# A change to a kernel

A Trainium2 kernel in raw Bass. Each change is traced through the code before it is run; then its result is given, and at the end why.

## The inputs

From the reference program:

~~~python
kernel_name = 'mk_hybrid_d1_jaxref_r4_cbfbf7'
_drawn_inputs = setup_inputs
def setup_inputs(seed: int=0):
    np.random.seed(seed)
    _w = jnp.asarray
    def _L0_attn_a_setup():
        import jax, jax.numpy as jnp
        import numpy as np
        D_MODEL = 256
        N_HEAD = 16
        SEQ = 512
        BATCH = 2
        key = jax.random.key(seed)
        x = jax.random.normal(key, (BATCH, SEQ, D_MODEL), dtype=jnp.float32)
        return {'x': x}
    _L0_attn_a_in = _L0_attn_a_setup()
    def _L0_attn_b_setup():
        import jax, jax.numpy as jnp
        import numpy as np
        B, S, D = (4, 512, 256)
        GAMMA = 1.0
        key = jax.random.key(seed)
        ks = jax.random.split(key, 9)
        scale = 1.0 / np.sqrt(D)
        return {'x': jax.random.normal(ks[0], (B, S, D), dtype=jnp.float32), 'Wq': jax.random.normal(ks[1], (D, D), dtype=jnp.float32) * scale, 'bq': jax.random.normal(ks[2], (D,), dtype=jnp.float32) * 0.01, 'Wk': jax.random.normal(ks[3], (D, D), dtype=jnp.float32) * scale, 'bk': jax.random.normal(ks[4], (D,), dtype=jnp.float32) * 0.01, 'Wv': jax.random.normal(ks[5], (D, D), dtype=jnp.float32) * scale, 'bv': jax.random.normal(ks[6], (D,), dtype=jnp.float32) * 0.01, 'Wo': jax.random.normal(ks[7], (D, D), dtype=jnp.float32) * scale, 'bo': jax.random.normal(ks[8], (D,), dtype=jnp.float32) * 0.01}
    _L0_attn_b_in = _L0_attn_b_setup()
    def _L0_ffn_setup():
        import jax, jax.numpy as jnp
        import numpy as np
        B, T, D, F_FF, E, K = (8, 512, 256, 1024, 8, 2)
        key = jax.random.key(seed)
        ks = jax.random.split(key, 6)
        s = 1.0 / np.sqrt(D)
        return {'x': jax.random.normal(ks[0], (B, T, D), jnp.float32), 'Wr': jax.random.normal(ks[1], (D, E), jnp.float32) * s, 'W1': jax.random.normal(ks[2], (E, D, F_FF), jnp.float32) * s, 'b1': jax.random.normal(ks[3], (E, F_FF), jnp.float32) * 0.01, 'W2': jax.random.normal(ks[4], (E, F_FF, D), jnp.float32) * (1.0 / np.sqrt(F_FF)), 'b2': jax.random.normal(ks[5], (E, D), jnp.float32) * 0.01}
    _L0_ffn_in = _L0_ffn_setup()
    _d = {'L0_attn_a_x': _L0_attn_a_in['x'], 'L0_attn_b_Wq': _L0_attn_b_in['Wq'], 'L0_attn_b_bq': _L0_attn_b_in['bq'], 'L0_attn_b_Wk': _L0_attn_b_in['Wk'], 'L0_attn_b_bk': _L0_attn_b_in['bk'], 'L0_attn_b_Wv': _L0_attn_b_in['Wv'], 'L0_attn_b_bv': _L0_attn_b_in['bv'], 'L0_attn_b_Wo': _L0_attn_b_in['Wo'], 'L0_attn_b_bo': _L0_attn_b_in['bo'], 'L0_ffn_Wr': _L0_ffn_in['Wr'], 'L0_ffn_W1': _L0_ffn_in['W1'], 'L0_ffn_b1': _L0_ffn_in['b1'], 'L0_ffn_W2': _L0_ffn_in['W2'], 'L0_ffn_b2': _L0_ffn_in['b2']}
    _x0 = _d['L0_attn_a_x']
    _d['L0_attn_a_x'] = jax.random.normal(jax.random.fold_in(jax.random.key(seed), 1), (2, 2048, 256), dtype=_x0.dtype)
    del _x0
    return _d
def setup_inputs(seed=0):
    import zlib
    import numpy as np
    out = dict(_drawn_inputs(seed))
    spreads = {}
    factors = {'L0_attn_b_bv': 7.633, 'L0_attn_b_bo': 8.0, 'L0_ffn_b1': 8.0, 'L0_ffn_b2': 6.736}
    for name, (base, spread) in spreads.items():
        noise = np.random.default_rng([zlib.crc32(name.encode()), seed]).standard_normal(out[name].shape)
        drawn = base * np.exp(spread * noise) if base else spread * noise
        out[name] = jnp.asarray(drawn.astype(out[name].dtype))
    for name, factor in factors.items():
        out[name] = (out[name] * factor).astype(out[name].dtype)
    return out
~~~

## The kernel

This version passes the check below. Parts that the changes do not touch are left out, as marked.

~~~python
from contextlib import ExitStack
import numpy as np
import concourse.bass as bass
from concourse import mybir
F32 = mybir.dt.float32
F32R = mybir.dt.float32r
F16 = mybir.dt.float16
U32 = mybir.dt.uint32
I32 = mybir.dt.int32
ALU = mybir.AluOpType
ACT = mybir.ActivationFunctionType
AX = mybir.AxisListType
P = 128
EPS = 1e-5
NB, S, D = 2, 2048, 256
TILES = S // P
CHUNK = 512
CHUNKS = S // CHUNK
TPC = CHUNK // P
KD = D // P
HEADS, HD = 16, 16
PAIRS = HEADS // 2
GROUPS = HEADS // 4
E, F = 8, 1024
FT = F // P
TOPK = 2
class Program:
# ... lines 28 to 36 left out
        sb = self.sb(ctx)
        self.x = sb("x", [P, NB * TILES, D], F32)
        self.ident = sb("ident", [P, P], F32)
# ... lines 40 to 57 left out
    def sb(self, ctx):
        return lambda name, shape, dt: ctx.enter_context(self.nc.sbuf_tensor(name, shape, dt))
    def ps(self, ctx):
        return lambda name, shape, dt: ctx.enter_context(self.nc.psum_tensor(name, shape, dt))
    def sems(self, stage, *names):
        made = [self.nc.alloc_semaphore(name=f"{stage}_{n}") for n in names]
        self.stage_sems.setdefault(stage, []).extend(made)
        return made
# ... lines 66 to 70 left out
        sb = pr.sb(ctx)
        self.pr = pr
# ... lines 73 to 79 left out
        pr = self.pr
# ... lines 81 to 85 left out
class Norm:
    CHAIN = 11
    def __init__(self, pr, st, b):
        self.pr, self.b, self.parts = pr, b, 0
        self.s_stats, self.s_aggr, self.s_chain = pr.sems(st, f"stats{b}", f"aggr{b}", f"newton{b}")
    def stats(self, dve, t):
        dve.bn_stats(self.pr.stats[:, t, :], self.pr.x[:, self.b * TILES + t, :]).then_inc(self.s_stats, 1)
    def guess(self, dve, first=0, end=TILES):
        pr, b, self.cut = self.pr, self.b, slice(first, end)
# ... lines 95 to 101 left out
        dve.tensor_scalar(v, pr.mv[:, b, self.cut, 1], EPS, None, ALU.add).then_inc(self.s_chain, 1)
# ... lines 103 to 105 left out
    def newton(self, dve, i):
        pr, done = self.pr, self.done + 3 * i
# ... lines 108 to 113 left out
        dve.scalar_tensor_tensor(out=y, in0=c, scalar=1.5, in1=y, op0=ALU.add, op1=ALU.mult).then_inc(self.s_chain, 1)
        if i == 2:
            dve.wait_ge(self.s_chain, self.CHAIN * self.parts)
    def rest(self, dve, first=0, end=TILES):
# ... lines 118 to 124 left out
class Routing:
    def __init__(self, pr, st, b, bank):
        self.pr, self.b, self.bank = pr, b, bank
        (self.s_shift, self.s_shifts, self.s_gathered, self.s_sum, self.s_pooled, self.s_logit, self.s_logits, self.s_best,
         self.s_chosen) = pr.sems(st, f"shift{b}", f"shifts{b}", f"gathered{b}", f"sum{b}", f"pooled{b}", f"logit{b}",
                                  f"logits{b}", f"best{b}", f"chosen{b}")
    def shift(self, dve):
        pr, b = self.pr, self.b
# ... lines 133 to 135 left out
        dve.tensor_reduce(out=pr.shift_sum[:], in_=pr.shift[:], axis=AX.X, op=ALU.add).then_inc(self.s_shifts, 1)
    def gather(self, dve, t):
        pr, b = self.pr, self.b
        xt, rstd = pr.x[:, b * TILES + t, :], pr.rstd[:, b, t:t + 1]
        if t == 0:
            dve.wait_ge(self.s_shifts, 1)
            dve.tensor_scalar(pr.gathered[:], xt, rstd, pr.shift_sum[:], ALU.mult, ALU.add).then_inc(self.s_gathered, 1)
# ... lines 143 to 146 left out
    def sums(self, pe):
        pe.wait_ge(self.s_gathered, TILES)
        for k in range(KD):
            mm = pe.matmul(self.bank[:, k:k + 1], self.pr.gathered[:, k * P:(k + 1) * P], self.pr.ones[:, 0:1], start=True, stop=True)
        mm.then_inc(self.s_sum, 1)
# ... lines 152 to 154 left out
    def products(self, pe):
        pe.wait_ge(self.s_pooled, 1)
        pe.wait_ge(self.pr.s_wr, 16)
        for k in range(KD):
            mm = pe.matmul(self.bank[0:1, 0:E], self.pr.pooled[:, k:k + 1], self.pr.wr[:, k, :], start=(k == 0), stop=(k == KD - 1))
        mm.then_inc(self.s_logit, 1)
    def choose(self, dve):
        pr, b = self.pr, self.b
# ... lines 163 to 169 left out
def load_batch(pr, sp, b):
    for c in range(CHUNKS):
        sp.dma_start(pr.x[:, b * TILES + c * TPC:b * TILES + (c + 1) * TPC, :],
                     pr.x_d[b, c * CHUNK:(c + 1) * CHUNK, :].rearrange("(t p) d -> p t d", p=P)).then_inc(pr.s_x[b][c], 16)
def setup(pr):
    nc = pr.nc
    s_zero, s_made = pr.sems("setup", "zero", "made")
    with ExitStack() as ctx:
# ... lines 178 to 182 left out
        def _(pool):
            pool.memset(pr.ident[:], 0.0).then_inc(s_zero, 1)
# ... lines 185 to 190 left out
def head_attention(pr, distance_inputs, cols, weights, mix):
    nc, x = pr.nc, pr.x
    GH = 4
    GD = GH * HD
    NG = NB * GROUPS
    with ExitStack() as ctx:
        sb, ps = pr.sb(ctx), pr.ps(ctx)
# ... lines 198 to 202 left out
        UR, SR = 8, 3
        probs = sb("a_probs", [P, UR, 2, CHUNK], F32)
        osb = sb("a_osb", [P, 2, CHUNK], F32)
        rden = sb("a_rden", [P, TPC, GH], F32)
# ... lines 207 to 213 left out
        (s_ones, s_xn, s_hi, s_lo_m, s_lo_f, s_tmov, s_tfix, s_emov, s_efix, s_scores, s_exp, s_mask, s_pv, s_ocopy,
         s_oturn, s_rden, s_onorm, s_added) = pr.sems(
# ... lines 216 to 233 left out
        for G, c, kind, kt in steps:
# ... lines 235 to 248 left out
        with nc.Block() as block:
# ... lines 250 to 258 left out
            def _(dve):
# ... lines 260 to 263 left out
                def split(job):
                    G, cc = divmod(job, CHUNKS)
                    b, g = divmod(G, GROUPS)
                    if cc == 0 and G >= 2:
                        dve.wait_ge(s_pv, output_end[CHUNKS * (G - 1) - 1])
# ... lines 269 to 275 left out
                    dve.wait_ge(s_xn, TPC * (job + 1))
# ... lines 277 to 310 left out
                for i, (G, c) in enumerate(outputs):
# ... lines 312 to 344 left out
                    if i in STATS_AT:
                        dve.wait_ge(s_added, CHUNKS * GROUPS)
# ... lines 347 to 353 left out
                    dve.wait_ge(s_pv, output_end[i])
# ... lines 355 to 357 left out
                    dve.reciprocal(rden[:], o[:, :, :, HD]).then_inc(s_rden, 1)
                    dve.wait_ge(s_rden, i + 1)
# ... lines 360 to 364 left out
                    dve.tensor_tensor(xv, xv, onorm[:], ALU.add).then_inc(s_added, 1)
# ... lines 366 to 370 left out
            def _(act):
                for u in range(len(units)):
# ... lines 373 to 375 left out
                    if u >= UR:
                        act.wait_ge(s_pv, units[u - UR][0] + 1)
# ... lines 378 to 406 left out
            def _(pe):
                turns = [0, 0]
                routed = []
                def spare_free():
                    sides, outs = turns
# ... lines 412 to 414 left out
                    if outs:
                        pe.wait_ge(s_added, outs)
# ... lines 417 to 419 left out
                def last_group(at):
# ... lines 421 to 431 left out
                    elif at == 18:
                        weights.product(pe, spare[:, 1, :], 1)
                        routed.append((weights.s_vo32, 1))
                    elif at == 20:
                        spare_free()
                        weights.bias(pe, spare[:, 1, :])
                        routed.append((weights.s_bias, 1))
                    elif at in (26, 28):
                        spare_free()
                        cols.turn(pe, (at - 26) // 2, spare[:, 0, :])
                        routed.append((cols.s_lo, (at - 26) // 2 + 1))
                    elif at == 30:
                        spare_free()
                        mix.spread(pe, 0, spare[:, 0, :])
                        routed.append((mix.s_gates, 1))
                    elif at == 32:
                        spare_free()
                        mix.turn_biases(pe, 0, spare[:, 0, :])
                        routed.append((mix.s_bcol, 1))
                def turn(job, side):
# ... lines 452 to 457 left out
                    for t in range(TPC):
                        for r in range(GH // 2):
                            mm = pe.transpose(turned(job, side)[:, (r * TPC + t) * P:(r * TPC + t + 1) * P],
                                              split[:, job % 2, t, 2 * r:2 * r + 2].rearrange("p a i j e -> p (a i j e)"),
                                              pr.ident16[:])
                    mm.then_inc(turned_job, 1)
                    turns[0] += 1
                def turn_out(i):
                    spare_free()
                    pe.wait_ge(s_ocopy, i + 1)
                    for t in range(TPC):
                        mm = pe.transpose(spare[:, i % 2, t * P:(t + 1) * P], osb[:, i % 2, t * P:(t + 1) * P], pr.ident[:])
                    mm.then_inc(s_oturn, 1)
                    turns[1] += 1
                def products(n):
                    G, c, kind, kt = steps[n]
                    i = CHUNKS * G + c
                    if kt == 0 and kind in ("full", "first"):
# ... lines 476 to 478 left out
                    for tile, skip, w, unit_of, col_of in pieces[kind]:
                        for j in range(GH):
                            u, col = first_unit[n] + unit_of[j // 2], col_of[j // 2]
                            mm = pe.matmul(spare[32 * j:32 * j + 32, i % 2, skip:skip + w], values[:, G % 2, kt + tile, j, :],
                                           probs[:, u % UR, j % 2, col:col + w], start=(kt == 0 and kind in ("full", "first")),
                                           stop=(kind == "last"), skip_group_check=True)
                    mm.then_inc(s_pv, 1)
# ... lines 486 to 490 left out
                for n, (G, c, kind, kt) in enumerate(steps):
                    if kt == 0 and kind in ("full", "first"):
                        pe.wait_ge(s_emov, CHUNKS * G + c + 1)
                        pe.wait_ge(s_efix, CHUNKS * G + c + 1)
                    for u in range(first_unit[n], first_unit[n + 1]):
                        if u >= SR:
                            pe.wait_ge(s_exp, u - SR + 1)
                        for tile, skip, w, unit_of, col_of in pieces[kind]:
                            q0, k0 = c * CHUNK + skip, (kt + tile) * P
                            for a in range(2):
                                if first_unit[n] + unit_of[a] != u:
                                    continue
                                for h in range(2):
                                    head = slice(64 * h, 64 * h + 64)
                                    mm = pe.matmul(scores[:, 2 * (u % SR) + h, col_of[a]:col_of[a] + w], fixed[head, G % 2, a, k0:k0 + P],
                                                   moving[head, G % 2, a, q0:q0 + w], start=True, stop=True)
                        mm.then_inc(s_scores, 1)
# ... lines 508 to 512 left out
                    if turned_outputs and n == output_end[turned_outputs - 1] + LAG + 2:
                        if turned_outputs - 1 == MEAN_AT:
                            spare_free()
                            routing.sums(pe)
                            routed.append((routing.s_pooled, 1))
                        if turned_outputs - 1 == CHOOSE_AT:
                            spare_free()
                            routing.products(pe)
                            routed.append((routing.s_logits, 1))
# ... lines 522 to 526 left out
                    if n % GS in TURN_AT and G + 1 < NG:
                        job, side = TURN_AT[n % GS]
                        turn(CHUNKS * (G + 1) + job, side)
                    if G == NG - 1:
# ... lines 531 to 535 left out
class Columns:
    RING = 4
    def __init__(self, pr, ctx):
        sb = pr.sb(ctx)
        self.pr = pr
        self.xn = sb("c_xn", [P, self.RING, D], F32)
        self.hi = sb("c_xhi", [P, KD, self.RING * 2 * P], F32R)
        self.lo = sb("c_xlo", [P, KD, self.RING * 2 * P], F32R)
        self.s_xn, self.s_turn, self.s_hi, self.s_lo = pr.sems("cols", "xn", "turn", "xhi", "xlo")
    def at(self, u):
        return slice((u % self.RING) * 2 * P, (u % self.RING + 1) * 2 * P)
    def chunk(self, u):
        return slice((u % self.RING) * 2 * P, (u % self.RING) * 2 * P + CHUNK)
    def norm(self, dve, u):
        pr = self.pr
# ... lines 551 to 556 left out
    def turn(self, pe, u, bank):
        pe.wait_ge(self.s_xn, 2 * u + 2)
        out = bank.rearrange("p (k n) -> p k n", k=KD)
        for i in range(2):
            for k in range(KD):
                mm = pe.transpose(out[:, k, i * P:(i + 1) * P], self.xn[:, (2 * u + i) % self.RING, k * P:(k + 1) * P], self.pr.ident[:])
        mm.then_inc(self.s_turn, 1)
    def high(self, act, u, bank):
        act.wait_ge(self.s_turn, u + 1)
        act.activation(self.hi[:, :, self.at(u)], bank.rearrange("p (k n) -> p k n", k=KD), ACT.Copy).then_inc(self.s_hi, 1)
    def high_vector(self, dve, u, bank):
        dve.wait_ge(self.s_turn, u + 1)
        dve.tensor_copy(self.hi[:, :, self.at(u)], bank.rearrange("p (k n) -> p k n", k=KD)).then_inc(self.s_hi, 1)
    def low(self, dve, u, bank):
# ... lines 571 to 580 stand in the diff
    WP = 16
    PIECES = [(0, 0, 1), (0, 1, 2), (0, 2, 4), (1, 0, 2), (1, 2, 4)]
    def __init__(self, pr, layer, ctx, cols):
        self.pr, self.layer, self.cols, self.st = pr, layer, cols, f"f{layer}"
        self.early = {}
        self.base = layer * NB * TILES
        sb, st = pr.sb(ctx), self.st
        BR = self.BR = TOPK * (FT + KD)
# ... lines 589 to 593 left out
        (self.s_tanh, self.s_gate, self.s_spread, self.s_gates, self.s_b2w, self.s_bturn, self.s_bcol, self.s_braw) = pr.sems(
            st, "tanh", "gate", "spread", "gates", "b2w", "bturn", "bcol", "braw")
        self.s_wh, self.s_wl, self.s_h, self.s_gelu, self.s_hh, self.s_hl, self.s_used, self.s_y = pr.sems(
            st, "wh", "wl", "h", "gelu", "hh", "hl", "used", "y")
        self.s_rturned, self.s_added = pr.sems(st, "result_turned", "result_added")
        self.s_raw = [pr.sems(st, f"raw1_{e}_{first}", f"raw2_{e}_{first}") for e, first, end in self.PIECES]
    def place_raw(self, ctx):
        sb = self.pr.sb(ctx)
        self.raw1 = sb(f"{self.st}_raw1", [P, TOPK, KD, F], F32)
        self.raw2 = sb(f"{self.st}_raw2", [P, TOPK, FT, D], F32)
# ... lines 604 to 610 left out
    def arrived(self, i):
        e, k, w = i // 8, i % 8 // 2, i % 2
        return self.s_raw[[e == pe and first <= k < end for pe, first, end in self.PIECES].index(True)][w]
# ... lines 614 to 618 left out
        pr, brow = self.pr, self.brow
# ... lines 620 to 625 left out
    def load_weights(self, sp, q, chosen, pieces):
        pr = self.pr
        for at in pieces:
            e, first, end = self.PIECES[at]
            n, units = chosen[e], slice(256 * first, 256 * end)
            if q >= 1:
                sp.wait_ge(self.s_wl, self.WP * (q - 1) + 8 * e + 2 * end)
            if q == 0 and (e, first) in self.early:
                to1, to2 = self.early[e, first]
            else:
                to1, to2 = self.raw1[:, e, :, units], self.raw2[:, e, 2 * first:2 * end, :]
# ... lines 637 to 645 left out
    def gate(self, dve, q):
        dve.wait_ge(self.s_tanh, 2 * (q + 1))
        dve.tensor_scalar(self.gate_row[0:1, 4:6], self.gate_row[0:1, 2:4], 0.5, 0.5, ALU.mult, ALU.add).then_inc(self.s_gate, 1)
# ... lines 649 to 654 left out
    def turn_biases(self, pe, q, bank):
        pe.wait_ge(self.s_braw, 4 * 16 * (q + 1))
        pe.transpose(bank[:, 0:self.BR], self.brow[:], self.pr.ident[0:self.BR, 0:self.BR]).then_inc(self.s_bturn, 1)
    def biases(self, dve, q, bank):
# ... lines 659 to 666 left out
        dve.scalar_tensor_tensor(out=b2w[:, q, 1, :], in0=bcol[:, q, o + KD:o + 2 * KD], scalar=gates[:, q, 1:2],
                                 in1=b2w[:, q, 0, :], op0=ALU.mult, op1=ALU.add).then_inc(self.s_b2w, 1)
def mixture(mix, loaded, last_layer):
    pr, cols, st, base = mix.pr, mix.cols, mix.st, mix.base
    nc, x = pr.nc, pr.x
    CS, BS, WP = mix.CS, mix.BS, mix.WP
    with ExitStack() as ctx:
        sb, ps = pr.sb(ctx), pr.ps(ctx)
        w1h = sb(f"{st}_w1h", [P, TOPK, KD, F], F32R)
        w1l = sb(f"{st}_w1l", [P, TOPK, KD, F], F32R)
        w2h = sb(f"{st}_w2h", [P, TOPK, FT, D], F32R)
        w2l = sb(f"{st}_w2l", [P, TOPK, FT, D], F32R)
        HR, LAG = 4, 3
        gel = sb(f"{st}_gelu", [P, HR, CHUNK], F32)
        hh = sb(f"{st}_hh", [P, HR, CHUNK], F32R)
        hl = sb(f"{st}_hl", [P, HR, CHUNK], F32R)
        ysb = sb(f"{st}_y", [P, KD, CHUNK], F32)
        hps = ps(f"{st}_h", [P, 2, CHUNK], F32)
        yps = ps(f"{st}_ypsum", [P, 2 * KD, CHUNK], F32)
        misc = ps(f"{st}_misc", [P, CHUNK], F32)
        side = ps(f"{st}_side", [P, CHUNK], F32)
        norms = {b: Norm(pr, st, b) for b in range(NB)}
        routing = Routing(pr, st, 1, side)
        s_wh, s_wl, s_h, s_gelu, s_hh, s_hl, s_used, s_y = (mix.s_wh, mix.s_wl, mix.s_h, mix.s_gelu, mix.s_hh, mix.s_hl,
                                                            mix.s_used, mix.s_y)
        s_rturned, s_added = mix.s_rturned, mix.s_added
# ... lines 693 to 699 left out
        def beside(n):
# ... lines 701 to 704 left out
            if not (last_layer and last_batch and c == CHUNKS - 1):
                for f, i in {7: 0, 10: 1}.items():
                    if f <= a <= f + 2:
                        work.append((("norm", "turn", "low")[a - f], base + (TILES // 2) * q + 2 * (c + 1) + i))
            if not last_batch:
                if at < 16:
                    work.append(("stats", (1, at)))
                if at == 16:
                    work.append(("norms", 1))
                if 17 <= at < 17 + TILES:
                    work.append(("gather", at - 17))
# ... lines 716 to 718 left out
                if 56 <= at:
                    work.append(("weights", (q + 1, at - 56)))
# ... lines 721 to 729 left out
        with nc.Block() as block:
            @block.sync
            def _(sp):
# ... lines 733 to 737 left out
                if last_layer:
                    for chunk in range(NB * CHUNKS):
                        b, c = divmod(chunk, CHUNKS)
                        sp.wait_ge(s_added, (TPC // 2) * (chunk + 1))
                        sp.dma_start(pr.out_d[b, c * CHUNK:(c + 1) * CHUNK, :].rearrange("(t p) d -> p t d", p=P),
                                     x[:, chunk * TPC:(chunk + 1) * TPC, :]).then_inc(pr.s_out, 16)
                    sp.wait_ge(pr.s_out, 16 * NB * CHUNKS)
            @block.tensor
            def _(pe):
                side_reads = []
                def side_free(s_read, count):
                    for s_last, last in side_reads:
                        pe.wait_ge(s_last, last)
# ... lines 751 to 767 left out
                def up(n):
# ... lines 769 to 776 left out
                    for k in range(KD):
                        mm = split_product(pe, hps[:, n % 2, :], w1h[:, e, k, j * P:(j + 1) * P], w1l[:, e, k, j * P:(j + 1) * P],
                                           cols.hi[:, k, cols.chunk(u)], cols.lo[:, k, cols.chunk(u)], k == 0, k == KD - 1)
                    mm.then_inc(s_h, 1)
                def down(n):
# ... lines 782 to 785 left out
                    if e == 0 and j == 0 and chunk >= 2:
                        pe.wait_ge(s_y, KD * (chunk - 1))
                    pe.wait_ge(s_hl, n + 1)
                    for k in range(KD):
                        mm = split_product(pe, yps[:, KD * (chunk % 2) + k, :], w2h[:, e, j, k * P:(k + 1) * P],
                                           w2l[:, e, j, k * P:(k + 1) * P], hh[:, n % HR, :], hl[:, n % HR, :],
                                           e == 0 and j == 0, e == TOPK - 1 and j == FT - 1)
                    mm.then_inc(s_used, 1)
                def turn_result(chunk, half):
                    n = chunk * (TPC // 2) + half
                    pe.wait_ge(s_y, KD * (chunk + 1))
                    if n >= 1:
                        pe.wait_ge(s_added, n)
                    for t in range(2):
                        for k in range(KD):
                            token = (2 * half + t) * P
                            mm = pe.transpose(misc[:, (t * KD + k) * P:(t * KD + k + 1) * P], ysb[:, k, token:token + P], pr.ident[:])
                    mm.then_inc(s_rturned, 1)
# ... lines 804 to 817 left out
            def _(act):
                def do(kind, what):
# ... lines 820 to 823 left out
                    elif kind == "weights":
                        q, i = what
                        act.wait_ge(mix.arrived(i), 16 * (q + 1))
                        if q >= 1:
                            last = (q - 1) * BS + (CHUNKS - 1) * CS + FT * (i // 8) + 2 * (i % 8 // 2) + 2
                            act.wait_ge((s_h, s_used)[i % 2], last)
                        act.activation(halves(i)[0], mix.raw(q, i), ACT.Copy).then_inc(s_wh, 1)
# ... lines 831 to 843 left out
            def _(dve):
# ... lines 845 to 872 left out
                def result(chunk):
                    q = chunk // CHUNKS
                    dve.wait_ge(s_used, (chunk + 1) * CS)
                    dve.wait_ge(mix.s_b2w, 2 * (q + 1))
                    if chunk >= 1:
                        dve.wait_ge(s_rturned, (TPC // 2) * chunk)
                    for k in range(KD):
                        dve.tensor_scalar(ysb[:, k, :], yps[:, KD * (chunk % 2) + k, :], mix.b2w[:, q, 1, k:k + 1], None, ALU.add)\
                           .then_inc(s_y, 1)
                def add_result(chunk, half):
                    dve.wait_ge(s_rturned, chunk * (TPC // 2) + half + 1)
                    xv = x[:, chunk * TPC + 2 * half:chunk * TPC + 2 * half + 2, :]
                    dve.tensor_tensor(xv, xv, misc[:].rearrange("p (t d) -> p t d", t=2), ALU.add).then_inc(s_added, 1)
                for i in range(AHEAD):
                    do("weights", (0, i))
                for n, (q, c, e, j) in enumerate(steps):
# ... lines 889 to 899 left out
                    if chunk >= 1 and at == 3:
                        result(chunk - 1)
                    if chunk >= 1 and at in (5, 6):
                        add_result(chunk - 1, at - 5)
                    for work in beside(n):
                        do(*work)
                result(NB * CHUNKS - 1)
                for half in range(2):
                    add_result(NB * CHUNKS - 1, half)
class DistanceWeights:
    def __init__(self, pr, ctx, inputs):
        sb = pr.sb(ctx)
        self.pr, self.inputs, self.sums, self.squares = pr, inputs, inputs.sums, inputs.squares
        self.hi, self.lo = {}, {}
        for name in ("q", "k", "vo"):
            self.hi[name] = sb(f"w{name}_hi", [P, KD, D], F32R)
            self.lo[name] = sb(f"w{name}_lo", [P, KD, D], F32R)
        self.raw = dict(inputs.raw, vo=inputs.raw["v"])
        (self.s_cols, self.s_bias_b, self.s_wide, self.s_vturn, self.s_vcol, self.s_vo, self.s_vo32, self.s_hi, self.s_lo, self.s_bvo,
         self.s_bias) = pr.sems("dw", "cols", "bias_b", "wide", "vturn", "vcol", "vo", "vo32", "hi", "lo", "bvo", "bias")
    def place_scratch(self, ctx):
        sb = self.pr.sb(ctx)
        self.vcol = sb("wv_turned", [P, KD, D], F32)
        self.bv_wide = sb("bv_wide", [P, KD, P], F32)
    def turn_biases(self, pe, bank):
        pe.wait_ge(self.pr.s_db, 4 * 16)
        pe.transpose(bank[:, 0:3 * KD], self.inputs.bias_rows[:], self.pr.ident[0:3 * KD, 0:3 * KD]).then_inc(self.s_cols, 1)
# ... lines 927 to 932 left out
    def turn_values(self, pe, bank):
        pe.wait_ge(self.pr.s_dw, 4 * 16)
        out = bank.rearrange("p (k n) -> p k n", k=KD)
        for r in range(KD):
            for k in range(KD):
                mm = pe.transpose(out[:, k, r * P:(r + 1) * P], self.raw["v"][:, r, k * P:(k + 1) * P], self.pr.ident[:])
        mm.then_inc(self.s_vturn, 1)
# ... lines 940 to 942 left out
    def product(self, pe, bank, r):
        pe.wait_ge(self.s_vcol, 1)
        for k in range(KD):
            mm = pe.matmul(bank[:, r * D:(r + 1) * D], self.vcol[:, k, r * P:(r + 1) * P], self.raw["o"][:, k, :],
                           start=(k == 0), stop=(k == KD - 1))
        mm.then_inc(self.s_vo, 1)
# ... lines 949 to 959 left out
    def bias(self, pe, bank):
        pe.wait_ge(self.s_wide, KD)
        for k in range(KD):
            pe.matmul(bank[:, 0:D], self.bv_wide[:, k, :], self.raw["o"][:, k, :], start=(k == 0), stop=False)
        pe.matmul(bank[:, 0:D], self.pr.ones[0:1, :], self.inputs.bo_row, start=False, stop=True).then_inc(self.s_bvo, 1)
    def read_bias(self, dve, bank):
        dve.wait_ge(self.s_bvo, 1)
        dve.tensor_copy(self.pr.bvo[:], bank[:, 0:D]).then_inc(self.s_bias, 1)
def distance_attention(pr, w, cols, mix):
    nc, x = pr.nc, pr.x
    NG = NB * CHUNKS
    STEPS = NG * TILES
    LAG = 3
    with ExitStack() as ctx:
        sb, ps = pr.sb(ctx), pr.ps(ctx)
        QR, DR, R = 3, 2, 3
        BASE = NB * TILES // 2
        khi = sb("d_khi", [P, KD, S], F32R)
        klo = sb("d_klo", [P, KD, S], F32R)
        qhi = sb("d_qhi", [P, KD, QR * CHUNK], F32R)
        qlo = sb("d_qlo", [P, KD, QR * CHUNK], F32R)
        vhi = sb("d_vhi", [P, TILES, D], F32R)
        vlo = sb("d_vlo", [P, TILES, D], F32R)
        qsq = sb("d_qsq", [P, QR, CHUNK], F32)
        nksq = sb("d_nksq", [P, NB, TILES], F32)
        dist = sb("d_dist", [P, DR, CHUNK], F32)
        score = sb("d_score", [P, 2, CHUNK], F32)
        p32 = sb("d_p32", [P, R, CHUNK], F32)
# ... lines 988 to 994 stand in the diff
        misc = ps("d_misc", [P, CHUNK], F32)
# ... lines 996 to 1003 stand in the diff
        tasks = [("q", 0), ("k", 0), ("k", 1), ("q", 1), ("k", 2), ("k", 3), ("q", 2), ("q", 3),
                 ("k", 4), ("q", 4), ("k", 5), ("q", 5), ("k", 6), ("q", 6), ("k", 7), ("q", 7)]
        task = {t: i for i, t in enumerate(tasks)}
        AT = {0: [("lengths", 1), ("project", 2, 0)],
              1: [("values", 1), ("project", 2, 1), ("norm", 4)],
              2: [("values", 2), ("lengths", 2), ("project", 3, 0), ("norm", 5)],
              3: [("turn", 4), ("project", 3, 1)],
# ... lines 1011 to 1058 left out
        BANKS = {0: 0, 7: 0, 14: 2, 15: 0}
# ... lines 1060 to 1063 left out
        def project_out(i, m):
            kind, g = tasks[i]
            if kind == "k":
                c = g % CHUNKS
                return khi[:, m, c * CHUNK:(c + 1) * CHUNK], klo[:, m, c * CHUNK:(c + 1) * CHUNK]
            c = g % QR
            return qhi[:, m, c * CHUNK:(c + 1) * CHUNK], qlo[:, m, c * CHUNK:(c + 1) * CHUNK]
        def square(i):
            return w.sums if i == 1 else w.squares
        def step(n):
            chunk, kt = divmod(n, TILES)
            return chunk, kt, chunk // CHUNKS, chunk % CHUNKS == 0
        def summed(n):
            return (TILES - 1) * (n // TILES) + max(n % TILES, 1)
        with nc.Block() as block:
# ... lines 1079 to 1085 left out
            def _(pe):
                turn_read, misc_read = [], []
                def free(reads):
                    for s_read, count in reads:
                        pe.wait_ge(s_read, count)
                    reads.clear()
                def turn(p):
                    bank = turn_bank("turn", p)
                    if p != 2:
                        free(turn_read)
                        turn_read.append((cols.s_lo, BASE + p + 1))
                    cols.turn(pe, BASE + p, bank)
                def values(p):
                    bank = turn_bank("values", p)
                    if p >= 1:
                        free(turn_read)
                        turn_read.append((s_vlo, p + 1))
                    pe.wait_ge(cols.s_lo, BASE + p + 1)
                    for t in range(2):
                        first = cols.at(BASE + p).start + t * P
                        for k in range(KD):
                            mm = split_product(pe, bank[:, t * D:(t + 1) * D], cols.hi[:, k, first:first + P], cols.lo[:, k, first:first + P],
                                               w.hi["vo"][:, k, :], w.lo["vo"][:, k, :], k == 0, k == KD - 1)
                    mm.then_inc(s_v, 1)
                def project(i, m):
# ... lines 1111 to 1117 stand in the diff
                    for k in range(KD):
                        mm = split_product(pe, outs[:, BANKS[i] + m, :], w.hi[kind][:, k, m * P:(m + 1) * P],
                                           w.lo[kind][:, k, m * P:(m + 1) * P], cols.hi[:, k, tokens],
                                           cols.lo[:, k, tokens], k == 0, k == KD - 1)
                    mm.then_inc(s_p, 1)
                def lengths(i):
                    kind, g = tasks[i]
                    free(misc_read)
                    misc_read.append((s_lenc, i + 1))
                    pe.wait_ge(s_sqsum, i + 1)
                    if kind == "q":
                        mm = pe.matmul(misc[:], pr.ones[:], square(i)[:, 0, :], start=True, stop=True)
                    else:
                        for t in range(TPC):
                            mm = pe.matmul(misc[:, t:t + 1], square(i)[:, 0, t * P:(t + 1) * P], pr.ones[:, 0:1], start=True, stop=True)
                    mm.then_inc(s_len, 1)
                def scores(n):
                    chunk, kt, b, first = step(n)
# ... lines 1136 to 1139 left out
                    else:
                        pe.wait_ge(s_dist, n - 1)
                    if kt == 0:
                        pe.wait_ge(s_lo, KD * (task["q", chunk] + 1))
                    if first and kt % TPC == 0:
                        pe.wait_ge(s_lo, KD * (task["k", chunk + kt // TPC] + 1))
                    q = slice((chunk % QR) * CHUNK, (chunk % QR + 1) * CHUNK)
                    for k in range(KD):
                        mm = split_product(pe, banks[:, n % 2, :], khi[:, k, kt * P:(kt + 1) * P], klo[:, k, kt * P:(kt + 1) * P],
                                           qhi[:, k, q], qlo[:, k, q], k == 0, k == KD - 1)
                    mm.then_inc(s_qk, 1)
# ... lines 1151 to 1167 stand in the diff
                    misc_read.append((s_rden, chunk + 1))
                    pe.wait_ge(s_acc, (TILES - 1) * (chunk + 1))
# ... lines 1170 to 1184 stand in the diff
                    mix.spread(pe, 0, misc)
                def turn_biases():
                    free(misc_read)
                    misc_read.append((mix.s_bcol, 1))
                    mix.turn_biases(pe, 0, misc)
                do = {"turn": turn, "values": values, "project": project, "lengths": lengths, "spread": spread,
                      "turn_biases": turn_biases}
# ... lines 1192 to 1195 left out
                project(1, 1)
                lengths(0)
                turn(3)
                values(0)
                for n in range(STEPS + LAG):
                    if n < STEPS:
                        scores(n)
# ... lines 1203 to 1212 stand in the diff
                        routing.sums(pe)
                    if (chunk, at) == (7, 1):
                        free(misc_read)
                        misc_read.append((routing.s_logits, 1))
                        routing.products(pe)
                    for kind, *what in AT.get(n, ()):
# ... lines 1219 to 1226 stand in the diff
                    cols.high(act, BASE + p, turn_bank("turn", p))
                def values_high(p):
                    act.wait_ge(s_v, p + 1)
                    t = 2 * (p % (TILES // 2))
                    act.activation(vhi[:, t:t + 2, :], turn_bank("values", p).rearrange("p (t d) -> p t d", t=2), ACT.Copy)\
                       .then_inc(s_vhi, 1)
                def project_high(i, m):
# ... lines 1234 to 1237 left out
                    act.activation(project_out(i, m)[0], outs[:, BANKS[i] + m, :], ACT.Identity, bias=bias).then_inc(s_hi, 1)
                    if i >= 2 and m == 0:
                        act.wait_ge(s_len, 1 if i == 2 else i)
                    act.activation(square(i)[:, m, :], outs[:, BANKS[i] + m, :], ACT.Square, bias=bias).then_inc(s_sq, 1)
                def second(n):
                    act.wait_ge(s_score, n + 1)
                    if n >= R:
# ... lines 1245 to 1256 stand in the diff
                project_high(0, 0)
                project_high(0, 1)
                high(2)
                project_high(1, 0)
                project_high(1, 1)
                high(3)
                values_high(0)
                for n in range(STEPS):
                    chunk, kt, b, first = step(n)
                    act.wait_ge(s_dist, n + 1)
                    if first and kt % TPC == 0:
                        act.wait_ge(s_lenc, task["k", chunk + kt // TPC] + 1)
                    if n >= 2:
                        act.wait_ge(s_p32, n - 1)
                    act.activation(score[:, n % 2, :], dist[:, n % DR, :], ACT.Exp, scale=-1.0,
# ... lines 1272 to 1284 stand in the diff
                def add_bias(p):
                    for t in (2 * p, 2 * p + 1):
                        pool.wait_ge(cols.s_xn, 2 * BASE + t + 1)
                        pool.tensor_tensor(x[:, t, :], x[:, t, :], pr.bvo[:], ALU.add).then_inc(s_xb, 1)
                def add_squares(i):
                    pool.wait_ge(s_sq, KD * (i + 1))
                    first, second = square(i)[:, 0, :], square(i)[:, 1, :]
                    pool.tensor_tensor(first, first, second, ALU.add).then_inc(s_sqsum, 1)
                def accumulate(n):
                    chunk, kt = divmod(n, TILES)
                    if kt == 0:
                        return
                    pool.wait_ge(s_p32, n + 1)
                    acc = psum_acc[:, chunk % 2, :]
                    if kt == 1:
                        if chunk == 0:
                            pool.wait_ge(s_len, 2)
                        if chunk >= 2:
                            pool.wait_ge(s_den, chunk - 1)
                        pool.tensor_tensor(acc, p32[:, (n - 1) % R, :], p32[:, n % R, :], ALU.add).then_inc(s_acc, 1)
                    else:
                        pool.wait_ge(s_acc, added[0])
                        pool.tensor_tensor(acc, acc, p32[:, n % R, :], ALU.add).then_inc(s_acc, 1)
                    added[0] += 1
# ... lines 1309 to 1322 left out
            def _(dve):
# ... lines 1324 to 1327 left out
                def values_low(p):
                    dve.wait_ge(s_vhi, p + 1)
                    t = 2 * (p % (TILES // 2))
                    dve.tensor_tensor(vlo[:, t:t + 2, :], turn_bank("values", p).rearrange("p (t d) -> p t d", t=2),
                                      vhi[:, t:t + 2, :].bitcast(F32), ALU.subtract).then_inc(s_vlo, 1)
                def project_low(i, m):
# ... lines 1334 to 1338 left out
                    dve.scalar_tensor_tensor(out=lo, in0=outs[:, BANKS[i] + m, :], scalar=pr.bias_b[:, 0 if kind == "q" else 1, m:m + 1],
                                             in1=hi.bitcast(F32), op0=ALU.add, op1=ALU.subtract).then_inc(s_lo, 1)
                def read_lengths(i):
                    kind, g = tasks[i]
                    dve.wait_ge(s_len, i + 1)
                    if kind == "q":
                        dve.tensor_copy(qsq[:, g % QR, :], misc[:]).then_inc(s_lenc, 1)
                    else:
                        b, c = divmod(g, CHUNKS)
                        dve.tensor_scalar(nksq[:, b, c * TPC:(c + 1) * TPC], misc[:, 0:TPC], -1.0, None, ALU.mult).then_inc(s_lenc, 1)
                def halves(n):
                    dve.wait_ge(s_p32, n + 1)
                    if n >= R:
                        dve.wait_ge(s_pv, n - R + 1)
                    dve.tensor_copy(phi[:, n % R, :], p32[:, n % R, :]).then_inc(s_phi, 1)
                    dve.wait_ge(s_phi, n + 1)
                    dve.tensor_tensor(plo[:, n % R, :], p32[:, n % R, :], phi[:, n % R, :].bitcast(F32), ALU.subtract)\
                       .then_inc(s_plo, 1)
                def denominators(chunk):
# ... lines 1358 to 1369 stand in the diff
                def gate():
                    mix.gate(dve, 0)
                def gates():
                    mix.gates(dve, 0, misc)
                def biases():
                    mix.biases(dve, 0, misc)
                do = {"turn": low, "values": values_low, "project": project_low, "lengths": read_lengths, "norm": norm,
                      "gate": gate, "spread": gates, "turn_biases": biases}
# ... lines 1378 to 1387 left out
                for n in range(STEPS + 2):
                    if n < STEPS:
                        chunk, kt, b, first = step(n)
                        dve.wait_ge(s_qk, n + 1)
                        if n >= DR:
                            dve.wait_ge(s_score, n - DR + 1)
                        if kt == 0:
                            dve.wait_ge(s_lenc, task["q", chunk] + 1)
                        dve.scalar_tensor_tensor(out=dist[:, n % DR, :], in0=banks[:, n % 2, :], scalar=-2.0,
                                                 in1=qsq[:, chunk % QR, :], op0=ALU.mult, op1=ALU.add).then_inc(s_dist, 1)
# ... lines 1398 to 1407 stand in the diff
                        second_norm.guess(dve)
                    if 14 + TILES <= n < 17 + TILES:
                        second_norm.newton(dve, n - 14 - TILES)
                    at = n - STEPS // NB
                    if 12 <= at < 12 + TILES // 2:
                        if at == 12:
                            dve.wait_ge(s_added, 2 * CHUNKS)
                        next_norm.stats(dve, 2 * (at - 12))
                        next_norm.stats(dve, 2 * (at - 12) + 1)
                    if at == 20:
                        next_norm.guess(dve)
                    if 21 <= at < 24:
                        next_norm.newton(dve, at - 21)
                    if at == 24:
                        routing.shift(dve)
                    if 25 <= at < 25 + TILES:
                        routing.gather(dve, at - 25)
                    if at == 48:
                        routing.mean(dve)
                    if at == 50:
                        routing.choose(dve)
                    for kind, *what in AT.get(n, ()):
                        if kind in do:
                            do[kind](*what)
                denominators(NG - 1)
                for half in range(2):
                    add_result(NG - 1, half)
def hybrid_block(nc, *args):
    with ExitStack() as ctx:
        pr = Program(nc, ctx, args)
        inputs = DistanceInputs(pr, ctx)
# ... lines 1439 to 1451 left out
        early = pr.sb(ctx)("early", [P, 2, CHUNK], F32)
# ... lines 1453 to 1462 left out
def kernel(**inputs):
# ... lines 1464 to 1467 left out
    for name in _INS:
        a = np.ascontiguousarray(inputs[name])
        arrays[f"in_{name}"] = a
        args.append(nc.dram_tensor(f"in_{name}", a.shape, mybir.dt.from_np(a.dtype), kind="ExternalInput").ap())
    args.append(nc.dram_tensor("out_0", (NB, S, D), F32, kind="ExternalOutput").ap())
# ... lines 1473 to 1475 left out
~~~

## The check

Each version is built for the chip and then run in the instruction-level simulator with its race detector on. The run must end, and the outputs must be finite and agree with the reference within bounds. A version can fail by a data race, a semaphore race, a deadlock, NaN or inf, wrong values, a read of memory that it has not written, or a refusal by the build. The simulator fills memory that was never written with NaN and refuses most reads of bytes that still belong to an earlier tile. The race detector takes semaphore waits and drains, with what follows from them, as order. Queue order serves between TensorE's matmuls and transposes, except in the row-tile case below; on another engine it does not order a compute instruction's write after an earlier compute instruction's read, whatever the distance. It also counts as data races, when nothing orders them, two engines on one PSUM bank and 32-partition quadrant, reads included; two matmuls from different row tiles of one tiling mode into one bank and quadrant; and two Pool instructions in which different Q7 cores both read or both write the same 16 partitions, the cores being counted from each operand's start partition. A wait on an engine's compute instruction covers its earlier compute instructions. Most reads of SBUF or PSUM bytes last written under another tensor's name are refused, padding included.

## Change 1, to the kernel above

~~~diff
--- before.py
+++ after.py
@@ -571,10 +571,10 @@
         dve.wait_ge(self.s_hi, u + 1)
         dve.tensor_tensor(self.lo[:, :, self.at(u)], bank.rearrange("p (k n) -> p k n", k=KD), self.hi[:, :, self.at(u)].bitcast(F32),
                           ALU.subtract).then_inc(self.s_lo, 1)
-def split_product(pe, out, fixed_hi, fixed_lo, moving_hi, moving_lo, first, last):
-    pe.matmul(out, fixed_hi, moving_hi, start=first, stop=False)
-    pe.matmul(out, fixed_hi, moving_lo, start=False, stop=False)
-    return pe.matmul(out, fixed_lo, moving_hi, start=False, stop=last)
+def split_product(pe, out, fixed_hi, fixed_lo, moving_hi, moving_lo, first, last, shared=False):
+    pe.matmul(out, fixed_hi, moving_hi, start=first, stop=False, skip_group_check=shared)
+    pe.matmul(out, fixed_hi, moving_lo, start=False, stop=False, skip_group_check=shared)
+    return pe.matmul(out, fixed_lo, moving_hi, start=False, stop=last, skip_group_check=shared)
 class Mixture:
     CS = TOPK * FT
     BS = CHUNKS * CS
@@ -988,7 +988,6 @@
         phi = sb("d_phi", [P, R, CHUNK], F32R)
         plo = sb("d_plo", [P, R, CHUNK], F32R)
         rden = sb("d_rden", [P, 2, TPC], F32)
-        ysb = sb("d_y", [P, KD, CHUNK], F32)
         psum_acc = w.sums
         banks = ps("d_banks", [P, 2, CHUNK], F32)
         turns = ps("d_turns", [P, CHUNK], F32)
@@ -996,8 +995,8 @@
         outs = ps("d_outs", [P, 2 * KD, CHUNK], F32)
         s_xb, s_v, s_vhi, s_vlo, s_p, s_hi, s_sq, s_lo, s_sqsum, s_len, s_lenc = pr.sems(
             "d", "xb", "v", "vhi", "vlo", "p", "hi", "sq", "lo", "sqsum", "len", "lenc")
-        (s_qk, s_dist, s_score, s_p32, s_phi, s_plo, s_acc, s_pv, s_den, s_rden, s_y, s_rturned, s_added) = pr.sems(
-            "d", "qk", "dist", "score", "prob", "probhi", "problo", "acc", "pv", "den", "rden", "y", "rturned", "added")
+        (s_qk, s_dist, s_score, s_p32, s_phi, s_plo, s_acc, s_pv, s_den, s_rden, s_added) = pr.sems(
+            "d", "qk", "dist", "score", "prob", "probhi", "problo", "acc", "pv", "den", "rden", "added")
         second_norm = Norm(pr, "d", 1)
         next_norm = Norm(pr, "d2", 0)
         routing = Routing(pr, "d", 0, misc)
@@ -1111,7 +1110,7 @@
                     kind, g = tasks[i]
                     pe.wait_ge(cols.s_lo, BASE + 2 * g + 2)
                     if i in (7, 8, 14, 15):
-                        pe.wait_ge(s_y, KD * {7: 1, 8: 3, 14: 4, 15: 5}[i])
+                        pe.wait_ge(s_added, 2 * {7: 0, 8: 2, 14: 3, 15: 4}[i] + m + 1)
                     elif i >= 2:
                         pe.wait_ge(s_lo, KD * (i - 1) + m + 1)
                     tokens = cols.chunk(BASE + 2 * g)
@@ -1151,17 +1150,18 @@
                 def weighted(n):
                     chunk, kt, b, first = step(n)
                     if kt == 0 and chunk in (3, 7):
-                        pe.wait_ge(s_y, KD * (chunk - 1))
+                        pe.wait_ge(s_added, 2 * (chunk - 1))
                     elif kt == 0:
                         pe.wait_ge(s_lo, KD * ({0: 0, 1: 6, 2: 7, 4: 13, 5: 14, 6: 15}[chunk] + 1))
                     if first and kt % 2 == 0:
                         pe.wait_ge(s_vlo, (TILES // 2) * b + kt // 2 + 1)
                     pe.wait_ge(s_phi, n + 1)
                     pe.wait_ge(s_plo, n + 1)
-                    for m in range(KD):
-                        mm = split_product(pe, outs[:, KD * (chunk % 2) + m, :], vhi[:, kt, m * P:(m + 1) * P],
-                                           vlo[:, kt, m * P:(m + 1) * P], phi[:, n % R, :], plo[:, n % R, :],
-                                           kt == 0, kt == TILES - 1)
+                    for t in range(TPC):
+                        tokens = slice(t * P, (t + 1) * P)
+                        mm = split_product(pe, outs[:, KD * (chunk % 2) + t // 2, (t % 2) * D:(t % 2 + 1) * D], phi[:, n % R, tokens],
+                                           plo[:, n % R, tokens], vhi[:, kt, :], vlo[:, kt, :], kt == 0 and t % 2 == 0,
+                                           kt == TILES - 1, shared=True)
                     mm.then_inc(s_pv, 1)
                 def denominator(chunk):
                     free(misc_read)
@@ -1170,15 +1170,6 @@
                     for t in range(TPC):
                         mm = pe.matmul(misc[:, t:t + 1], psum_acc[:, chunk % 2, t * P:(t + 1) * P], pr.ones[:, 0:1], start=True, stop=True)
                     mm.then_inc(s_den, 1)
-                def turn_result(chunk, half):
-                    free(misc_read)
-                    misc_read.append((s_added, 2 * chunk + half + 1))
-                    pe.wait_ge(s_y, KD * (chunk + 1))
-                    for t in range(2):
-                        for k in range(KD):
-                            q = (2 * half + t) * P
-                            mm = pe.transpose(misc[:, (t * KD + k) * P:(t * KD + k + 1) * P], ysb[:, k, q:q + P], pr.ident[:])
-                    mm.then_inc(s_rturned, 1)
                 def spread():
                     free(misc_read)
                     misc_read.append((mix.s_gates, 1))
@@ -1203,10 +1194,8 @@
                     if n >= LAG:
                         weighted(n - LAG)
                     chunk, at = divmod(n, TILES)
-                    if 1 <= chunk < NG and at == 3:
+                    if 1 <= chunk < NG and at == 2:
                         denominator(chunk - 1)
-                    if 1 <= chunk < NG and at in (7, 9):
-                        turn_result(chunk - 1, (at - 7) // 2)
                     if (chunk, at) == (6, 14):
                         free(misc_read)
                         misc_read.append((routing.s_pooled, 1))
@@ -1219,8 +1208,6 @@
                         if kind in do:
                             do[kind](*what)
                 denominator(NG - 1)
-                for half in range(2):
-                    turn_result(NG - 1, half)
             @block.scalar
             def _(act):
                 def high(p):
@@ -1245,12 +1232,6 @@
                         act.wait_ge(s_plo, n - R + 1)
                         act.wait_ge(s_acc, summed(n - R))
                     act.activation(p32[:, n % R, :], score[:, n % 2, :], ACT.Exp).then_inc(s_p32, 1)
-                def result(chunk):
-                    act.wait_ge(s_pv, TILES * (chunk + 1))
-                    if chunk >= 1:
-                        act.wait_ge(s_rturned, 2 * chunk)
-                    for m in range(KD):
-                        act.activation(ysb[:, m, :], outs[:, KD * (chunk % 2) + m, :], ACT.Copy).then_inc(s_y, 1)
                 def tanh():
                     mix.tanh(act, 0, routing.s_chosen)
                 do = {"turn": high, "values": values_high, "project": project_high, "tanh": tanh}
@@ -1272,13 +1253,10 @@
                                    bias=nksq[:, b, kt:kt + 1]).then_inc(s_score, 1)
                     if n >= 1:
                         second(n - 1)
-                    if chunk >= 1 and kt == 4:
-                        result(chunk - 1)
                     for kind, *what in AT.get(n, ()):
                         if kind in do:
                             do[kind](*what)
                 second(STEPS - 1)
-                result(NG - 1)
             @block.gpsimd
             def _(pool):
                 added = [0]
@@ -1358,12 +1336,12 @@
                     dve.wait_ge(s_den, chunk + 1)
                     dve.reciprocal(rden[:, chunk % 2, :], misc[:, 0:TPC]).then_inc(s_rden, 1)
                 def add_result(chunk, half):
-                    dve.wait_ge(s_rturned, 2 * chunk + half + 1)
+                    dve.wait_ge(s_pv, TILES * (chunk + 1))
                     dve.wait_ge(s_rden, chunk + 1)
                     for t in range(2):
                         tile = chunk * TPC + 2 * half + t
                         dve.wait_ge(s_xb, tile + 1)
-                        add = dve.scalar_tensor_tensor(out=x[:, tile, :], in0=misc[:, t * D:(t + 1) * D],
+                        add = dve.scalar_tensor_tensor(out=x[:, tile, :], in0=outs[:, KD * (chunk % 2) + half, t * D:(t + 1) * D],
                                                        scalar=rden[:, chunk % 2, 2 * half + t:2 * half + t + 1],
                                                        in1=x[:, tile, :], op0=ALU.mult, op1=ALU.add)
                     add.then_inc(s_added, 1)
@@ -1398,10 +1376,10 @@
                     if n >= 2:
                         halves(n - 2)
                     chunk, at = divmod(n, TILES)
-                    if 1 <= chunk < NG and at == 4:
+                    if 1 <= chunk < NG and at == 2:
                         denominators(chunk - 1)
-                    if 1 <= chunk < NG and at in (7, 9):
-                        add_result(chunk - 1, (at - 7) // 2)
+                    if 1 <= chunk < NG and at in (3, 4):
+                        add_result(chunk - 1, at - 3)
                     if 13 <= n < 13 + TILES:
                         second_norm.stats(dve, n - 13)
                     if n == 13 + TILES:
~~~

### Trace

1. Hunks, in order.
 - `split_product` gains `shared`, passed as `skip_group_check`.
 - `ysb` (SBUF) and semaphores `s_y`, `s_rturned` go.
 - `project` for tasks 7, 8, 14, 15 waits `s_added` instead of `s_y`.
 - `weighted` waits `s_added` for chunks 3 and 7. Its product puts tokens on partitions: `phi`/`plo` stationary, `vhi`/`vlo` moving, output in halves of `outs` banks.
 - PE `turn_result` goes, with its `misc_read` entries. PE `denominator` moves from at 3 to at 2.
 - ACT `result` goes.
 - DVE `add_result` reads `outs` after `s_pv`. `denominators` moves from at 4 to at 2, and `add_result` from at 7 and 9 to at 3 and 4.

2. Shapes of the new product. The stationary `phi[:, n % R, tokens]` is [128 keys, 128 tokens] and the moving `vhi[:, kt, :]` is [128 keys, 256]. The output is 128 tokens by 256 features, in columns `(t % 2) * D` onward of bank `KD * (chunk % 2) + t // 2`. All four pieces are F32R, and the three terms are hi·hi, hi·lo, lo·hi. 256 fp32 columns are half of a 2 KiB bank, so no matmul crosses a bank. The tile read back is `2 * half + t`, bank offset `half`, columns `t * D`, which is the same map. Orientation holds.

3. Does the shared bank keep its sums? At kt = 0, t = 0 carries `start=True` and clears the bank's bits, then writes columns 0:256. t = 1 has start false and finds columns 256:512 clear, so its first term overwrites and the next two add. t = 2 and 3 repeat this in the next bank. At kt = 7 every flag is false and everything accumulates. At kt = 15 only `stop` changes. The Trainium skill's PSUM page gives this as a valid idiom for groups with disjoint columns: first_mm only on the first matmul issued in the bank. No start falls between the two groups' contributions.

4. Is a bank rewritten before DVE has read it? `add_result(c, h)` raises `s_added` to 2c + h + 1 and reads bank h of chunk c's pair. `project(7, m)` waits m + 1, which is chunk 0's half m. Task 8 waits 5 + m (chunk 2), task 14 waits 7 + m (chunk 3), task 15 waits 9 + m (chunk 4). Weighted chunk 3 waits 4 and chunk 7 waits 12. The increment sits on the second of the half's two adds, and a wait on it covers the first. The filling lines of `BANKS` are left out, but the new waits name the same chunks as the old `s_y` counts. PE on bank m and DVE on bank 1 - m touch different banks.

5. Does `rden[:, chunk % 2, :]` lose its write-after-read order now that `turn_result` is gone? The reciprocal of chunk 2 needs `s_den` at 3. PE issues `denominator(2)` at n = 50. At n = 35 PE passed weighted chunk 2's `s_lo` wait on task 7, whose `project(7, 1)` waited `s_added` 2. Chunk 0's reads are therefore ordered. Chunk 3 follows the `s_added` 4 wait, chunk 4 follows project 8, chunk 5 follows 14, chunk 6 follows 15 and chunk 7 follows the wait for 12. This is covered.

6. Operands of the new add: `in0` is PSUM, `in1` and the scalar are SBUF, the output is SBUF, all from partition 0. Only one tensor input is in PSUM. The `s_xb` and `s_rden` waits remain. The pool lines that place `add_bias` are left out, so how early `s_xb` arrives cannot be read.

7. First trip of the moved calls. PE at n = 18 issues scores(18), weighted(15) and denominator(0), which waits `s_acc` 15. DVE at n = 18 waits `s_qk` 19, does halves(16), then waits `s_den` 1. weighted(15) needs `s_plo` 16, made by halves(15) at DVE n = 17. Pool needs `s_p32` 16, which ACT makes at its n = 16. At n = 19 DVE needs `s_pv` 16, already issued. Nothing circular shows here, provided every entry PE frees from `misc_read` is made by DVE before its n = 18 `denominators`. A `lengths` at AT[17] is read by DVE at its own AT[17], in time.

8. That condition must hold for each chunk, and the other users of `misc` are the routing calls. PE issues `routing.sums` at (6, 14), n = 110, registering `s_pooled`. At (7, 1), n = 113, it frees that, appends `(routing.s_logits, 1)` and issues `routing.products`. The next chunk-based user is `denominator(6)` at (7, 2), n = 114, whose first line is `free(misc_read)`. PE thus waits `s_logits` ≥ 1 before issuing the matmuls that raise `s_den` to 7.

9. Who raises `s_logits`, and when? It is made from the logits that `products` puts in the bank, announced by `s_logit`. The DVE method that follows is `choose`, whose body (lines 163 to 169) is left out. `mean` runs before `products` can run, since `products` waits `s_pooled`, so it cannot hold the increment. DVE calls `choose` at `at == 50` with `at = n - STEPS // NB`. STEPS is 8·16 = 128 and half is 64, so this is n = 114.

10. DVE order within n = 114: the distance op, `halves(112)`, then chunk = 7 and at = 2, so `denominators(6)` with `dve.wait_ge(s_den, 7)`. Only later in the same iteration comes `routing.choose(dve)`. DVE stops at `s_den` 7. PE's `denominator(6)`, the sole source of that seventh increment, stops at `s_logits` 1. The increment lies behind DVE's stalled wait. Both queues issue in order, so neither moves.

11. Could an earlier free remove the entry? If AT[113] held another `misc` user, PE would wait for the same `s_logits` even sooner, before `denominator(6)`. The cycle remains. In the version before the change, PE waited at n = 115 and DVE's `denominators` came at n = 116, after `choose` at 114. The move from 4 to 2 on DVE is what crosses it.

12. Weighing. The product layout, written bits, bank releases and `rden` reuse close. The n = 114 cycle depends on no timing and appears on every schedule: DVE waits for `s_den` 7, PE for `s_logits` 1. The output of the last two chunks is never reached. The only unseen support is that `choose` carries the `s_logits` increment, and the order of the routing calls leaves no other printed place for it. The forecast is a deadlock late in the distance-attention block.

Verdict before the run: it deadlocks (chance of passing: 3 in 100).

### Result

The version deadlocked.

~~~text
DeadlockException: Deadlock detected!
simulate(): machine quiescent with 10 timeline(s) still parked — deadlock:
  Core 0: PE waits for DVE, DVE waits for PE.
  Core 0: PE is stuck at I-15203 (EventSemaphore, just before kernel.py:1171): d_logits0 (Sem162) is 0 and must be >= 1. DVE I-18490 (TensorCopy, kernel.py:164) would add 1, but comes 1 instruction after I-18488, where DVE is stuck.
  Core 0: DVE is stuck at I-18488 (Reciprocal, kernel.py:1337): d_den (Sem180) is 6 and must be >= 7. PE I-15207 (Matmult, kernel.py:1171) would add 1, but comes 4 instructions after I-15203, where PE is stuck; 1 more instruction would add to it.
  Core 0: SP is stuck at I-12049 (TensorLoad, kernel.py:617): d_chosen0 (Sem164) is 0 and must be >= 2. DVE I-18494 (MaxIndex, kernel.py:168) would add 1, but comes 3 instructions after I-18488, where DVE is stuck; 1 more instruction would add to it.
  Core 0: ACT is stuck at I-16514 (EventSemaphore, just before kernel.py:1252): d_dist (Sem173) is 115 and must be >= 116. DVE I-18498 (TensorScalarPtr, kernel.py:1374) would add 1, but comes 6 instructions after I-18488, where DVE is stuck; 12 more instructions would add to it.
  Core 0: PL is stuck at I-17027 (E
~~~

## Trying a fix

Step 10 found it: PE's d_logits0 wait, before line 1171, needs `choose` (line 164), which DVE reaches only after line 1337 waits for d_den 7. `choose` must precede `denominators(6)`. Moving it from n = 114 to 113, when PE issues `products`, keeps every change.

~~~diff
--- before.py
+++ after.py
@@ -1403,5 +1403,5 @@
                     if at == 48:
                         routing.mean(dve)
-                    if at == 50:
+                    if at == 49:
                         routing.choose(dve)
                     for kind, *what in AT.get(n, ()):
~~~

At n = 113 DVE has finished `mean` and `halves(111)`. PE reaches `products` needing only `s_pooled` and `halves(110)`, both from n = 112, so `choose` completes and `s_logits` rises before DVE reaches `denominators(6)`. Result adds for chunk 6 follow without a new cycle. A left-out body or `AT` entry, or a race in the last two chunks that the stop hid, is the remaining risk, and it looks small. Chance of passing: 88 in 100.

The patched version passed the check.

The pass confirms that `choose` at n = 113 breaks the cycle; the patched version was not run on a chip. It cures the fault and keeps the whole change. It makes DVE wait for nothing new from PE before its distance op of n = 114: that op waits for `s_qk` 115 from `scores(114)`, which PE issues after `products`. By the code, placing `choose` above `denominators` within n = 114 would also serve (not run). The forecast's "needing only `s_pooled` and `halves(110)`" is false: `products` also waits for `s_wr`, and `scores(113)` for `s_dist` 112.

## Why change 1 failed

The rule comes from the code: when a bank's release and a wait on its next user sit on one in-order queue, the release has to come first. Before the change, DVE ran `choose` at n = 114 and `denominators(6)` at n = 116, which kept that order. A chip would hang too: the Trainium skill's "Debugging Trainium Hangs" page lists an unsatisfiable set of semaphore waits as a cause of a hang (not run).

The trace in hindsight. The forecast of a deadlock was right, and steps 8 to 10 decided it. Step 8 is loose in one clause, which changes nothing: besides the routing calls and `denominator`, `lengths`, `spread` and `turn_biases` also write `misc`. Step 9 rested on the left-out body of `choose`; the message settles it by placing the `d_logits0` increment at line 164. Step 4 rested partly on the left-out lines around `BANKS`, and step 6 left the timing of `s_xb` open. The patched version's pass shows no fault there in the simulator. Step 7's proviso about the entries that PE frees from `misc_read` is where the cycle arose.

To carry over. When a change moves a use of a shared buffer, or a wait on that use, to an earlier trip, list the buffer's previous user at every trip, and check that the engine which must release the buffer does so before its own wait on the new use, within one loop body as well.
